# A change to a kernel

A Trainium2 kernel in raw Bass. Each change is traced through the code before it is run; then its result is given, and at the end why.

## The inputs

The reference program's inputs, by name, type and shape:

~~~text
r_dense_t: float32 [512, 256]
ids: int32 [512, 26]
tbl_0: float32 [1000, 64]
tbl_1: float32 [12500, 64]
tbl_2: float32 [1250, 64]
tbl_3: float32 [12500, 64]
tbl_4: float32 [12500, 64]
tbl_5: float32 [125000, 64]
tbl_6: float32 [1000, 64]
tbl_7: float32 [12500, 64]
tbl_8: float32 [1000, 64]
tbl_9: float32 [12500, 64]
tbl_10: float32 [125000, 64]
tbl_11: float32 [1250, 64]
tbl_12: float32 [1250, 64]
tbl_13: float32 [1250, 64]
tbl_14: float32 [1250, 64]
tbl_15: float32 [1000, 64]
tbl_16: float32 [1250, 64]
tbl_17: float32 [12500, 64]
tbl_18: float32 [1000, 64]
tbl_19: float32 [12500, 64]
tbl_20: float32 [12500, 64]
tbl_21: float32 [1000, 64]
tbl_22: float32 [1000, 64]
tbl_23: float32 [125000, 64]
tbl_24: float32 [1000, 64]
tbl_25: float32 [1250, 64]
W_top1: float32 [768, 512]
b_top1: float32 [512]
W_top2: float32 [512, 256]
b_top2: float32 [256]
W_top3: float32 [256, 1]
L0_rec_Wd: float32 [128, 256]
L0_rec_gd: float32 [128]
L0_rec_bd: float32 [128]
L0_rec_Ws: float32 [128, 64]
L0_rec_gs: float32 [128]
L0_rec_bs: float32 [128]
L0_rec_Wsi: float32 [32, 26]
L0_rec_gsi: float32 [32]
L0_rec_bsi: float32 [32]
L0_rec_Wl: float32 [512, 528]
L0_rec_gl: float32 [512]
L0_rec_bl: float32 [512]
~~~

## The kernel

This version passes the check below. Parts that the changes do not touch are left out, as marked.

~~~python
from contextlib import ExitStack
import numpy as np
import concourse.bass as bass
from concourse import mybir
ALU = mybir.AluOpType
ACT = mybir.ActivationFunctionType
AX = mybir.AxisListType
F32 = mybir.dt.float32
I32 = mybir.dt.int32
P = 128
BATCH = 512
TILES = BATCH // P
NT = 26
D = 64
E = 128
PROJ = 32
HALVES = 2
HALF = P // HALVES
GATHERS = HALF * NT // P
BLOCKS = 4
BS = HALF // BLOCKS
MB = HALVES * BS
COLS = BS * PROJ
SLOTS = PROJ + 2
ZC = PROJ + 1
DENSE = 256
DK = DENSE // P
MAXD = 512
DIMS = 384
ZK = DIMS // P
# ... lines 31 to 33 left out
PAIR_CHUNKS = 5
FEATS = PAIR_CHUNKS + 1
AUX = P - PROJ
SX, ONE = AUX - 2, AUX - 1
# ... lines 38 to 55 left out
def columns(widths):
    at, out = 0, {}
    for name, w in widths:
        out[name] = (at, at + w)
        at += w
    return out, at
VEC, VECS = columns([("gs", 1), ("gd", 1), ("bd", 1), ("gl", ZK), ("bl", ZK), ("b1", H1 // P), ("b2", H2 // P),
                     ("w3", H2 // P), ("gi", 5), ("bi", 5), ("gj", 5), ("bj", 5)])
CON, CONS = columns([("ident", P), ("centre", P), ("pick_i", 5 * PROJ), ("pick_j", 5 * PROJ), ("is_x", 5),
                     ("not_x", 5), ("spread", int(SPREAD_AT[-1]))])
def build(nc, table, ids, offsets, dense, consts, vecs, bs_row, wd_t, ws2, wsi_rep, wl_t, w1_t, w2_t, out):
    with ExitStack() as ctx:
        def sb(name, shape, dt=F32):
            return ctx.enter_context(nc.sbuf_tensor(name, shape, dt))
# ... lines 70 to 83 stand in the diff
        gram = sb("gram", [P, P])
        proj_w = sb("proj_w", [P, HALVES, E])
        wsi_raw = sb("wsi_raw", [P, GATHERS, PROJ])
        wsi_mean = sb("wsi_mean", [P, GATHERS])
# ... lines 88 to 94 stand in the diff
        wl = sb("wl", [P, FEATS, MAXD])
        w1 = sb("w1", [P, ZK + DK, H1])
        w2 = sb("w2", [P, H1 // P, H2])
        gj = sb("gj", [P, PAIR_CHUNKS])
        gj0 = sb("gj0", [P, PAIR_CHUNKS])
        bj = sb("bj", [P, PAIR_CHUNKS])
        gij = sb("gij", [P, PAIR_CHUNKS])
# ... lines 102 to 125 stand in the diff
        rstd_p = sb("rstd_p", [E, MB])
        terms = sb("terms", [E, 2, MB, SLOTS])
        pairs = sb("pairs", [P, ZC, PROJ])
        feats = sb("feats", [P, AUX + ZC * PROJ])
        packed = sb("packed", [P, 3, P])
# ... lines 131 to 137 stand in the diff
        h2_t = sb("h2_t", [P, H2 // P, P])
        y_row = sb("y_row", [1, BATCH])
        s_ids, s_con, s_vec, s_ws, s_wsi, s_bs, s_dense, s_wd, s_wl, s_w12, s_out = map(sem, (
# ... lines 141 to 146 stand in the diff
            "s_wsi_mean", "s_wsi_m", "s_wsi_c", "s_spread", "s_shift_ps", "s_shift"))
        s_pair_v, s_aux_ij, s_aux_w, s_wl_aux_ps, s_wl_aux, s_wl_g = map(sem, (
            "s_pair_v", "s_aux_ij", "s_aux_w", "s_wl_aux_ps", "s_wl_aux", "s_wl_g"))
        s_dt_ps, s_dt, s_x_ps, s_x_stats, s_x_mv, s_x_std, s_x_rstd, s_x_n, s_xt_ps, s_xt, s_xs_ps, s_xs = map(sem, (
            "s_dt_ps", "s_dt", "s_x_ps", "s_x_stats", "s_x_mv", "s_x_std", "s_x_rstd", "s_x_n", "s_xt_ps", "s_xt",
# ... lines 152 to 159 stand in the diff
            "s_feats", "s_ft_ps", "s_ft", "s_wide", "s_z_stats", "s_z_mv", "s_z_std", "s_z_rstd", "s_z_n", "s_zt_ps",
            "s_zt"))
        s_h1_ps, s_h1, s_h2_ps, s_h2, s_y_ps, s_y = map(sem, ("s_h1_ps", "s_h1", "s_h2_ps", "s_h2", "s_y_ps", "s_y"))
        def c(name):
            a, b = CON[name]
            return con[:, a:b]
        def v(name, k=0):
            a = VEC[name][0] + k
# ... lines 168 to 173 stand in the diff
            sp.dma_start(ids_raw[:], ids).then_inc(s_ids, 16)
            sp.dma_start(ids_off[:], offsets).then_inc(s_ids, 16)
            sp.dma_start(con[:], consts).then_inc(s_con, 16)
# ... lines 177 to 185 stand in the diff
            sp.wait_ge(s_y, TILES)
            sp.dma_start(out, y_row[:]).then_inc(s_out, 16)
# ... lines 188 to 195 stand in the diff
            pool.memset(feats[:, 0:SX], 0.0).then_inc(s_zeroed, 1)
            pool.memset(feats[:, ONE:ONE + 1], 1.0).then_inc(s_zeroed, 1)
            pool.memset(aux_w[:], 0.0).then_inc(s_zeroed, 1)
            pool.wait_ge(s_idx, 1)
            for t in range(TILES):
                for j in range(BLOCKS):
                    for i in new_gathers(j):
                        for h in range(HALVES):
                            at = (t * HALVES + h) * GATHERS + i
                            pool.indirect_dma_start(
                                emb[:, t, i, h * D:(h + 1) * D], None, table,
                                bass.IndirectOffsetOnAxis(ap=idx[:, at:at + 1], axis=0),
                            ).then_inc(s_rows[t * BLOCKS + j], 16)
        @block.tensor
        def _(pe):
            pe.wait_ge(s_con, 16)
            pe.wait_ge(s_ids_sum, 1)
            n = TILES * HALVES * GATHERS
            pe.transpose(turn_ps[:, 0:n], ids_sum[:], ident[0:n, 0:n]).then_inc(s_ids_t, 1)
            pe.wait_ge(s_ws, 16)
            pe.matmul(gram_ps[:, 0:P], c("centre"), ws_sb[:], start=True, stop=True).then_inc(s_ws_ps, 1)
# ... lines 217 to 262 stand in the diff
            def gram_rows(g):
                pe.wait_ge(s_emb_t, g + 1)
                if g == 0:
                    pe.wait_ge(s_gram, 2)
# ... lines 267 to 273 stand in the diff
                t, j = divmod(g, BLOCKS)
                pe.wait_ge(s_emb_n, g + 1)
                if g == 0:
                    pe.wait_ge(s_spread, len(SPREADS))
                if g:
                    pe.wait_ge(s_spr, g)
                mine = [k for k, s in enumerate(SPREADS) if s[0] == j]
                for k in mine:
                    _, i, lo, n = SPREADS[k]
                    last = pe.matmul(spread_ps[:, lo * PROJ:(lo + n) * PROJ], emb_n[:, t % 2, i, :],
                                     spread[:, SPREAD_AT[k]:SPREAD_AT[k + 1], :], start=(k == mine[0]),
# ... lines 285 to 300 stand in the diff
                    q, b = divmod(m, MB // 4)
                    last = pe.matmul(pair_ps[PROJ * q:PROJ * (q + 1), b * ZC:(b + 1) * ZC],
                                     terms[:, g % 2, m, 2:SLOTS], terms[:, g % 2, m, 0:ZC], start=True, stop=True,
                                     tile_position=(0, PROJ * q))
# ... lines 305 to 312 stand in the diff
                    pe.wait_ge(s_packed, t + 1)
# ... lines 314 to 320 stand in the diff
                if t == 0:
                    pe.wait_ge(s_wl_g, PAIR_CHUNKS)
                    pe.wait_ge(s_wl_aux, 1)
                if t:
                    pe.wait_ge(s_h1, t)
                for k in range(FEATS):
                    last = pe.matmul(wide_ps[:], feats_t[:, k, :], wl[:, k, :], start=(k == 0), stop=(k == FEATS - 1))
# ... lines 328 to 335 stand in the diff
                if t == 0:
                    pe.wait_ge(s_w12, 32)
                for m in range(H1 // P):
                    for k in range(ZK + DK):
                        rhs = z_t[:, k, :] if k < ZK else dense_t[:, t, k - ZK, :]
                        last = pe.matmul(wide_ps[:, m * P:(m + 1) * P], w1[:, k, m * P:(m + 1) * P], rhs,
                                         start=(k == 0), stop=(k == ZK + DK - 1))
# ... lines 343 to 423 stand in the diff
                    act.wait_ge(s_rstd_e, g)
                n = HALVES * len(new_gathers(g % BLOCKS))
                act.activation(std_e[:, 0:n], var_c[:, 0:n], ACT.Sqrt, bias=eps[:]).then_inc(s_std_e, 1)
            def proj_std(g):
                act.wait_ge(s_var_p, g + 1)
                if g:
                    act.wait_ge(s_rstd_p, g)
# ... lines 431 to 444 stand in the diff
                if j == 0 and t:
                    act.wait_ge(s_feats, t)
                n = MB // 4
                act.copy(pairs[:, :, j * n:(j + 1) * n].rearrange("p j b -> p b j"),
                         pair_ps[:, 0:n * ZC].rearrange("p (b j) -> p b j", j=ZC)).then_inc(s_pairs, 1)
            def pack_pairs(t):
# ... lines 451 to 453 left out
                grid = feats[:, P:AUX + ZC * PROJ].rearrange("b (j i) -> b j i", i=PROJ)
                act.copy(packed[:, 0, :].rearrange("b (j i) -> b j i", i=16), grid[:, 8:16, 8:24])
                act.copy(packed[:, 1, :].rearrange("b (j i) -> b j i", i=16), grid[:, 16:24, 16:32])
                act.copy(packed[:, 2, :].rearrange("b (a j i) -> b a j i", a=2, i=8),
                         grid[:, 8:, 24:32].rearrange("b (a j) i -> b a j i", j=8)[:, 0::2]).then_inc(s_packed, 1)
            def copy_feats(t, part):
                act.wait_ge(s_ft_ps, 2 * t + part + 1)
# ... lines 461 to 474 stand in the diff
                act.wait_ge(s_h1_ps, t + 1)
                if t:
                    act.wait_ge(s_h2_ps, t)
                for m in range(H1 // P):
                    last = act.activation(h1_t[:, m, :], wide_ps[:, m * P:(m + 1) * P], ACT.Relu, bias=v("b1", m))
                last.then_inc(s_h1, 1)
            def relu2(t):
                act.wait_ge(s_h2_ps, t + 1)
# ... lines 483 to 527 stand in the diff
            dve.tensor_copy(idx[:], turn_ps[:, 0:TILES * HALVES * GATHERS]).then_inc(s_idx, 1)
            dve.wait_ge(s_vec, 16)
            dve.wait_ge(s_ws_c, 1)
            dve.tensor_scalar(ws_cg[:], ws_c[:], v("gs"), None, ALU.mult).then_inc(s_ws_cg, 1)
            dve.wait_ge(s_wsi, 16)
            dve.tensor_reduce(wsi_mean[:], wsi_raw[:], AX.X, ALU.add).then_inc(s_wsi_mean, 1)
            dve.wait_ge(s_wsi_mean, 1)
            dve.tensor_scalar(wsi_m[:], wsi_mean[:], 1.0 / PROJ, None, ALU.mult).then_inc(s_wsi_m, 1)
            dve.wait_ge(s_wsi_m, 1)
            dve.tensor_tensor(wsi_c[:], wsi_raw[:], wsi_m[:].unsqueeze(2).to_broadcast([P, GATHERS, PROJ]),
                              ALU.subtract).then_inc(s_wsi_c, 1)
            dve.wait_ge(s_con, 16)
            dve.wait_ge(s_wsi_c, 1)
            for k, (_, i, _, n) in enumerate(SPREADS):
                mask = c("spread")[:, SPREAD_AT[k]:SPREAD_AT[k + 1]]
                dve.tensor_tensor(spread[:, SPREAD_AT[k]:SPREAD_AT[k + 1], :],
                                  mask.unsqueeze(2).to_broadcast([P, n, PROJ]),
# ... lines 545 to 587 stand in the diff
                w = len(rows)
                e = emb[:, t, rows[0]:rows[0] + w, :]
                dve.wait_ge(s_gram_rows, g + 1)
                dve.tensor_tensor(prod[:, 0:w * P].rearrange("p (i c) -> p i c", c=P),
                                  gram_ps[:, 0:w * P].rearrange("p (i c) -> p i c", c=P), e, ALU.mult)\
                   .then_inc(s_prod, 1)
                dve.wait_ge(s_prod, g + 1)
                dve.tensor_reduce(var_e[:, 0:2 * w], prod[:, 0:w * P].rearrange("p (n d) -> p n d", d=D), AX.X,
                                  ALU.add).then_inc(s_var_e, 1)
# ... lines 597 to 600 left out
            def normalise_rows(g):
                t, j = divmod(g, BLOCKS)
# ... lines 603 to 606 left out
                dve.reciprocal(rstd_e[:, 0:2 * w], std_e[:, 0:2 * w]).then_inc(s_rstd_e, 1)
                dve.wait_ge(s_rstd_e, g + 1)
                if t >= 2:
                    dve.wait_ge(s_spread_ps, (t - 1) * BLOCKS)
                dve.tensor_tensor(emb_n[:, t % 2, rows[0]:rows[0] + w, :].rearrange("p i (h d) -> p (i h) d", d=D),
# ... lines 612 to 637 stand in the diff
                    dve.wait_ge(s_ft_ps, 2 * t)
                dve.tensor_copy(feats[:, SX:SX + 1], x_sum[:, t:t + 1])
                dve.transpose(feats[:, AUX:AUX + ZC * PROJ], pairs[:].rearrange("p j b -> p (j b)")).then_inc(s_feats, 1)
            def normalise_z(t):
                dve.wait_ge(s_wide, t + 1)
                dve.bn_stats(z_stats[:], wide_ps[:]).then_inc(s_z_stats, 1)
                dve.wait_ge(s_z_stats, t + 1)
# ... lines 645 to 669 stand in the diff
    get = {k: np.asarray(a) for k, a in inputs.items() if not k.startswith("tbl_")}
    a = {"table": np.concatenate(tables, axis=0)}
    first = np.concatenate([[0], np.cumsum([x.shape[0] for x in tables])])[:NT]
    n = TILES * HALVES * GATHERS
    a["ids"] = get["ids"].reshape(n, P)
    a["offsets"] = np.tile(first, BATCH).reshape(n, P).astype(np.float32)
    a["dense"] = get["r_dense_t"].reshape(TILES, 2, BLOCKS, 2, 8, DENSE).transpose(0, 1, 3, 2, 4, 5)\
        .reshape(TILES, P, DENSE)
    a["wd_t"] = get["L0_rec_Wd"].T
    a["ws2"] = np.concatenate([get["L0_rec_Ws"]] * 2, axis=1)
    a["wsi_rep"] = np.tile(get["L0_rec_Wsi"].T, (HALF, 1)).reshape(GATHERS, P, PROJ)
    a["bs_row"] = get["L0_rec_bs"].reshape(1, E)
    chunks = pair_chunks()
    wl_t = get["L0_rec_Wl"].T
    packed = np.zeros((PAIR_CHUNKS, P, MAXD), np.float32)
    con = np.zeros((P, CONS), np.float32)
    vec = np.zeros((P, VECS), np.float32)
    def cols(name, k=0, w=1):
        return slice(CON[name][0] + k * w, CON[name][0] + (k + 1) * w)
# ... lines 689 to 698 left out
        for name, src, at in (("gi", "gsi", i), ("bi", "bsi", i), ("gj", "gsi", np.maximum(j - 1, 0)),
                              ("bj", "bsi", np.maximum(j - 1, 0))):
# ... lines 701 to 708 left out
    for name, src, w in (("gs", "L0_rec_gs", 1), ("gd", "L0_rec_gd", 1), ("bd", "L0_rec_bd", 1),
                         ("gl", "L0_rec_gl", ZK), ("bl", "L0_rec_bl", ZK), ("b1", "b_top1", H1 // P),
                         ("b2", "b_top2", H2 // P), ("w3", "W_top3", H2 // P)):
# ... lines 712 to 732 left out
~~~

## The check

Each version is built for the chip and then run in the instruction-level simulator with its race detector on. The run must end, and the outputs must be finite and agree with the reference within bounds. A version can fail by a data race, a semaphore race, a deadlock, NaN or inf, wrong values, a read of memory that it has not written, or a refusal by the build. The simulator fills memory that was never written with NaN and refuses most reads of bytes that still belong to an earlier tile.

## Change 1, to the kernel above

~~~diff
--- before.py
+++ after.py
@@ -70,14 +70,14 @@
         def sem(name):
             return ctx.enter_context(nc.semaphore(name))
         banks = [ctx.enter_context(nc.psum_tensor(f"bank{i}", [P, 512], F32)) for i in range(8)]
-        turn_ps, gram_ps, spread_ps, proj_a_ps, proj_b_ps, pair_ps, wide_ps, misc_ps = banks
+        turn_ps, gram_ps, spread_ps, wide_ps, pair_ps = banks[0:3] + banks[6:8]
+        proj_ps = banks[3:6]
         con = sb("con", [P, CONS])
         vec = sb("vec", [P, VECS])
         ids_raw = sb("ids_raw", [TILES * HALVES * GATHERS, P], I32)
         ids_off = sb("ids_off", [TILES * HALVES * GATHERS, P])
         ids_sum = sb("ids_sum", [TILES * HALVES * GATHERS, P])
         idx = sb("idx", [P, TILES * HALVES * GATHERS], I32)
-        bs_b = sb("bs_b", [NT, E])
         ws_sb = sb("ws_sb", [E, 2 * D])
         ws_c = sb("ws_c", [E, 2 * D])
         ws_cg = sb("ws_cg", [E, 2 * D])
@@ -88,7 +88,6 @@
         wsi_m = sb("wsi_m", [P, GATHERS])
         wsi_c = sb("wsi_c", [P, GATHERS, PROJ])
         spread = sb("spread", [P, int(SPREAD_AT[-1]), PROJ])
-        shift = sb("shift", [E, PROJ])
         wd = sb("wd", [P, DK, E])
         dense_sb = sb("dense_sb", [P, TILES, DENSE])
         dense_t = sb("dense_t", [P, TILES, DK, P])
@@ -102,24 +101,24 @@
         aux_w = sb("aux_w", [P, PAIR_CHUNKS, P])
         aux_i = sb("aux_i", [P, PAIR_CHUNKS, PROJ])
         aux_j = sb("aux_j", [P, PAIR_CHUNKS, PROJ])
-        ones = sb("ones", [P, 2])
+        ones = sb("ones", [P, P])
         eps = sb("eps", [P, 1])
-        x_stats = sb("x_stats", [P, 6])
-        x_mv = sb("x_mv", [P, 2])
-        x_rstd = sb("x_rstd", [P, 2])
-        x_n = sb("x_n", [P, E])
+        x_stats = sb("x_stats", [P, TILES, 6])
+        x_mv = sb("x_mv", [P, TILES, 2])
+        x_std = sb("x_std", [P, TILES])
+        x_rstd = sb("x_rstd", [P, TILES])
+        x_n = sb("x_n", [P, TILES, E])
         x_t = sb("x_t", [E, TILES, P])
         x_sum = sb("x_sum", [P, TILES])
         emb = sb("emb", [P, TILES, GATHERS, HALVES * D])
-        emb_t = sb("emb_t", [P, 4 * P])
+        emb_t = sb("emb_t", [P, 2, 4 * P])
         prod = sb("prod", [P, 4 * P])
         var_e = sb("var_e", [P, 8])
         var_c = sb("var_c", [P, 8])
         std_e = sb("std_e", [P, 8])
         rstd_e = sb("rstd_e", [P, 8])
         emb_n = sb("emb_n", [P, 2, GATHERS, HALVES * D])
-        spr = sb("spr", [P, COLS])
-        y1 = sb("y1", [E, MB, PROJ])
+        spr = sb("spr", [P, 2, HALVES, COLS])
         sq = sb("sq", [E, MB, PROJ])
         var_p = sb("var_p", [E, MB])
         std_p = sb("std_p", [E, MB])
@@ -131,7 +130,8 @@
         feats_t = sb("feats_t", [P, FEATS, P])
         z_stats = sb("z_stats", [P, 6])
         z_mv = sb("z_mv", [P, 2])
-        z_rstd = sb("z_rstd", [P, 2])
+        z_std_sb = sb("z_std_sb", [P, 1])
+        z_rstd = sb("z_rstd", [P, 1])
         z_n = sb("z_n", [P, DIMS])
         z_t = sb("z_t", [P, ZK, P])
         h1_t = sb("h1_t", [P, H1 // P, P])
@@ -141,6 +141,7 @@
             "s_ids", "s_con", "s_vec", "s_ws", "s_wsi", "s_bs", "s_dense", "s_wd", "s_wl", "s_w12", "s_out"))
         s_rows = [sem(f"s_rows{g}") for g in range(TILES * BLOCKS)]
         s_ids_sum, s_ids_t, s_idx = map(sem, ("s_ids_sum", "s_ids_t", "s_idx"))
+        s_zeroed_w = sem("s_zeroed_w")
         s_zeroed, s_ws_ps, s_ws_c, s_gram_ps, s_gram = map(sem, ("s_zeroed", "s_ws_ps", "s_ws_c", "s_gram_ps", "s_gram"))
         s_ws_cg, s_proj_ps, s_proj_w = map(sem, ("s_ws_cg", "s_proj_ps", "s_proj_w"))
         s_wsi_mean, s_wsi_m, s_wsi_c, s_spread, s_shift_ps, s_shift = map(sem, (
@@ -152,8 +153,8 @@
             "s_xs_ps", "s_xs"))
         s_turn, s_emb_t, s_gram_rows, s_prod, s_var_e, s_var_c, s_std_e, s_rstd_e, s_emb_n = map(sem, (
             "s_turn", "s_emb_t", "s_gram_rows", "s_prod", "s_var_e", "s_var_c", "s_std_e", "s_rstd_e", "s_emb_n"))
-        s_spread_ps, s_spr, s_proj, s_y1, s_sq, s_var_p, s_std_p, s_rstd_p, s_terms, s_pair_ps, s_pairs = map(sem, (
-            "s_spread_ps", "s_spr", "s_proj", "s_y1", "s_sq", "s_var_p", "s_std_p", "s_rstd_p", "s_terms",
+        s_spread_ps, s_spr, s_proj, s_sq, s_var_p, s_std_p, s_rstd_p, s_terms, s_pair_ps, s_pairs = map(sem, (
+            "s_spread_ps", "s_spr", "s_proj", "s_sq", "s_var_p", "s_std_p", "s_rstd_p", "s_terms",
             "s_pair_ps", "s_pairs"))
         s_packed = sem("s_packed")
         s_feats, s_ft_ps, s_ft, s_wide, s_z_stats, s_z_mv, s_z_std, s_z_rstd, s_z_n, s_zt_ps, s_zt = map(sem, (
@@ -168,6 +169,8 @@
             return vec[:, a:a + 1]
         ident = c("ident")
         BLOCKS_ALL = TILES * BLOCKS
+        FINISH = BLOCKS - 1 + 4
+        LAST = BLOCKS * (TILES - 1) + FINISH + 3
         block = ctx.enter_context(nc.Block())
         @block.sync
         def _(sp):
@@ -177,9 +180,11 @@
             sp.dma_start(ws_sb[:], ws2).then_inc(s_ws, 16)
             sp.dma_start(wsi_raw[:], wsi_rep.rearrange("i p c -> p i c")).then_inc(s_wsi, 16)
             sp.dma_start(vec[:], vecs).then_inc(s_vec, 16)
-            sp.dma_start(bs_b[:], bs_row.to_broadcast([NT, E])).then_inc(s_bs, 16)
             sp.dma_start(dense_sb[:], dense.rearrange("t p c -> p t c")).then_inc(s_dense, 16)
             sp.dma_start(wd[:], wd_t.rearrange("(k p) e -> p k e", p=P)).then_inc(s_wd, 16)
+            sp.wait_ge(s_zeroed_w, 4)
+            sp.dma_start(proj_w[D:D + 1, 0, :], bs_row).then_inc(s_bs, 16)
+            sp.dma_start(proj_w[0:1, 1, :], bs_row).then_inc(s_bs, 16)
             sp.dma_start(wl[:, 0:PAIR_CHUNKS, :], wl_t.rearrange("(k p) o -> p k o", p=P)).then_inc(s_wl, 16)
             sp.dma_start(w1[:], w1_t.rearrange("(k p) o -> p k o", p=P)).then_inc(s_w12, 16)
             sp.dma_start(w2[:], w2_t.rearrange("(k p) o -> p k o", p=P)).then_inc(s_w12, 16)
@@ -188,8 +193,6 @@
             sp.wait_ge(s_out, 16)
         @block.gpsimd
         def _(pool):
-            pool.memset(gram[:], 0.0).then_inc(s_zeroed, 1)
-            pool.memset(proj_w[:], 0.0).then_inc(s_zeroed, 1)
             pool.memset(ones[:], 1.0).then_inc(s_zeroed, 1)
             pool.memset(eps[:], EPS).then_inc(s_zeroed, 1)
             pool.memset(terms[:, :, :, 0:1], 1.0).then_inc(s_zeroed, 1)
@@ -217,46 +220,60 @@
             pe.wait_ge(s_ws_c, 1)
             pe.matmul(spread_ps[:, 0:P], ws_c[:], ws_c[:], start=True, stop=True).then_inc(s_gram_ps, 1)
             pe.wait_ge(s_ws_cg, 1)
-            pe.transpose(proj_a_ps[:, 0:P], ws_cg[:], ident).then_inc(s_proj_ps, 1)
-            pe.wait_ge(s_bs, 16)
+            pe.transpose(proj_ps[0][:, 0:P], ws_cg[:], ident).then_inc(s_proj_ps, 1)
+            pe.wait_ge(s_zeroed, 6)
             pe.wait_ge(s_wsi_c, 1)
-            pe.matmul(proj_b_ps[:, 0:PROJ], bs_b[:], wsi_c[0:NT, 0, :], start=True, stop=True).then_inc(s_shift_ps, 1)
+            pe.matmul(pair_ps[:, 0:PROJ], ones[0:NT, :], wsi_c[0:NT, 0, :], start=True, stop=True)\
+              .then_inc(s_shift_ps, 1)
             pe.wait_ge(s_dense, 16)
+            pe.wait_ge(s_proj_w, HALVES)
+            for t in range(TILES):
+                bank, at = proj_ps[1 + t // 2], (t % 2) * DK * P
+                for k in range(DK):
+                    last = pe.transpose(bank[:, at + k * P:at + (k + 1) * P], dense_sb[:, t, k * P:(k + 1) * P], ident)
+                if t % 2:
+                    last.then_inc(s_dt_ps, 1)
             pe.wait_ge(s_wd, 16)
             for t in range(TILES):
-                if t:
-                    pe.wait_ge(s_dt, t)
+                if t % 2 == 0:
+                    pe.wait_ge(s_dt, t // 2 + 1)
                 for k in range(DK):
-                    last = pe.transpose(misc_ps[:, k * P:(k + 1) * P], dense_sb[:, t, k * P:(k + 1) * P], ident)
-                last.then_inc(s_dt_ps, 1)
-                pe.wait_ge(s_dt, t + 1)
-                if t:
-                    pe.wait_ge(s_x_n, t)
-                for k in range(DK):
-                    last = pe.matmul(wide_ps[:, 0:E], dense_t[:, t, k, :], wd[:, k, :],
+                    last = pe.matmul(proj_ps[0][:, t * P:(t + 1) * P], dense_t[:, t, k, :], wd[:, k, :],
                                      start=(k == 0), stop=(k == DK - 1))
                 last.then_inc(s_x_ps, 1)
+            for t in range(TILES):
                 pe.wait_ge(s_x_n, t + 1)
-                if t:
-                    pe.wait_ge(s_xt, t)
-                pe.transpose(pair_ps[:, 0:P], x_n[:], ident).then_inc(s_xt_ps, 1)
-                pe.wait_ge(s_xt, t + 1)
-                if t:
-                    pe.wait_ge(s_xs, t)
-                pe.matmul(wide_ps[:, E:E + 1], x_t[:, t, :], ones[:, 0:1], start=True, stop=True).then_inc(s_xs_ps, 1)
-            pe.wait_ge(s_wl, 16)
-            pe.wait_ge(s_aux_w, 3)
-            pe.wait_ge(s_xs, TILES)
-            for k in range(PAIR_CHUNKS):
-                last = pe.matmul(wide_ps[:], aux_w[:, k, :], wl[:, k, :], start=(k == 0), stop=(k == PAIR_CHUNKS - 1))
-            last.then_inc(s_wl_aux_ps, 1)
+                last = pe.transpose(wide_ps[:, t * P:(t + 1) * P], x_n[:, t, :], ident)
+            last.then_inc(s_xt_ps, 1)
+            def sum_x():
+                pe.wait_ge(s_xt, 1)
+                pe.wait_ge(s_shift, 1)
+                for t in range(TILES):
+                    last = pe.matmul(pair_ps[:, t:t + 1], x_t[:, t, :], ones[:, 0:1], start=True, stop=True)
+                last.then_inc(s_xs_ps, 1)
+            def aux_weights():
+                pe.wait_ge(s_wl, 16)
+                pe.wait_ge(s_aux_w, 3)
+                for k in range(PAIR_CHUNKS):
+                    last = pe.matmul(wide_ps[:], aux_w[:, k, :], wl[:, k, :], start=(k == 0),
+                                     stop=(k == PAIR_CHUNKS - 1))
+                last.then_inc(s_wl_aux_ps, 1)
+            def turn_free(g):
+                pe.wait_ge(s_emb_t, g)
+                t, j = divmod(g - 2 - FINISH, BLOCKS)
+                if t >= 0 and j == 0:
+                    pe.wait_ge(s_ft, 2 * (t + 1))
+                if t >= 0 and j == 2:
+                    pe.wait_ge(s_zt, t + 1)
+                if t >= 0 and j == 3:
+                    pe.wait_ge(s_y, t + 1)
             def turn(g):
                 t, j = divmod(g, BLOCKS)
                 pe.wait_ge(s_rows[g], 16 * HALVES * len(new_gathers(j)))
                 if g == 0:
                     pe.wait_ge(s_idx, 1)
                 if g:
-                    pe.wait_ge(s_emb_t, g)
+                    turn_free(g)
                 for n, i in enumerate(new_gathers(j)):
                     last = pe.transpose(turn_ps[:, n * P:(n + 1) * P], emb[:, t, i, :], ident)
                 last.then_inc(s_turn, 1)
@@ -267,7 +284,7 @@
                 if g:
                     pe.wait_ge(s_prod, g)
                 for n, _ in enumerate(new_gathers(g % BLOCKS)):
-                    last = pe.matmul(gram_ps[:, n * P:(n + 1) * P], emb_t[:, n * P:(n + 1) * P], gram[:],
+                    last = pe.matmul(gram_ps[:, n * P:(n + 1) * P], emb_t[:, g % 2, n * P:(n + 1) * P], gram[:],
                                      start=True, stop=True)
                 last.then_inc(s_gram_rows, 1)
             def spread_rows(g):
@@ -285,16 +302,21 @@
                                      stop=(k == mine[-1]), skip_group_check=True)
                 last.then_inc(s_spread_ps, 1)
             def project(g):
-                pe.wait_ge(s_spr, g + 1)
                 if g == 0:
-                    pe.wait_ge(s_proj_w, HALVES)
-                    pe.wait_ge(s_shift, 1)
-                if g:
-                    pe.wait_ge(s_y1, HALVES * g)
-                for h, bank in enumerate((proj_a_ps, proj_b_ps)):
-                    pe.matmul(bank[:], proj_w[:, h, :], spr[:], start=True, stop=True).then_inc(s_proj, 1)
+                    pe.wait_ge(s_bs, 32)
+                    pe.wait_ge(s_shift, 2 * HALVES)
+                    pe.wait_ge(s_x_n, TILES)
+                for h in range(HALVES):
+                    n = HALVES * g + h
+                    pe.wait_ge(s_spr, n + 1)
+                    if n >= 3:
+                        pe.wait_ge(s_terms, n - 2)
+                    pe.matmul(proj_ps[n % 3][:], proj_w[:, h, :], spr[:, g % 2, h, :], start=True, stop=True)\
+                      .then_inc(s_proj, 1)
             def pair(g):
-                pe.wait_ge(s_terms, g + 1)
+                pe.wait_ge(s_terms, HALVES * (g + 1))
+                if g == 0:
+                    pe.wait_ge(s_xs, 1)
                 if g:
                     pe.wait_ge(s_pairs, g)
                 for m in range(MB):
@@ -305,8 +327,8 @@
                 last.then_inc(s_pair_ps, 1)
             def turn_feats(t, part):
                 pe.wait_ge(s_feats, t + 1)
-                if part == 0 and t:
-                    pe.wait_ge(s_y, t)
+                if part == 0:
+                    pe.wait_ge(s_emb_t, min(4 * t + FINISH + 2, BLOCKS_ALL))
                 if part:
                     pe.wait_ge(s_ft, 2 * t + 1)
                 if part == 0:
@@ -314,7 +336,7 @@
                 parts = [feats[:, P:2 * P], feats[:, 2 * P:3 * P], packed[:, 0, :], packed[:, 1, :], packed[:, 2, :],
                          feats[:, 0:P]]
                 for n, k in enumerate((range(0, 4), range(4, FEATS))[part]):
-                    last = pe.transpose(misc_ps[:, n * P:(n + 1) * P], parts[k], ident)
+                    last = pe.transpose(turn_ps[:, n * P:(n + 1) * P], parts[k], ident)
                 last.then_inc(s_ft_ps, 1)
             def wide(t):
                 pe.wait_ge(s_ft, 2 * (t + 1))
@@ -328,8 +350,10 @@
                 last.then_inc(s_wide, 1)
             def turn_z(t):
                 pe.wait_ge(s_z_n, t + 1)
+                pe.wait_ge(s_emb_t, min(4 * t + FINISH + 4, BLOCKS_ALL))
+                pe.wait_ge(s_ft, 2 * (t + 1))
                 for k in range(ZK):
-                    last = pe.transpose(misc_ps[:, k * P:(k + 1) * P], z_n[:, k * P:(k + 1) * P], ident)
+                    last = pe.transpose(turn_ps[:, k * P:(k + 1) * P], z_n[:, k * P:(k + 1) * P], ident)
                 last.then_inc(s_zt_ps, 1)
             def layer1(t):
                 pe.wait_ge(s_zt, t + 1)
@@ -343,81 +367,97 @@
                 last.then_inc(s_h1_ps, 1)
             def layer2(t):
                 pe.wait_ge(s_h1, t + 1)
+                pe.wait_ge(s_emb_t, min(4 * t + FINISH + 5, BLOCKS_ALL))
+                pe.wait_ge(s_zt, t + 1)
                 for m in range(H2 // P):
                     for k in range(H1 // P):
-                        last = pe.matmul(misc_ps[:, m * P:(m + 1) * P], w2[:, k, m * P:(m + 1) * P], h1_t[:, k, :],
+                        last = pe.matmul(turn_ps[:, m * P:(m + 1) * P], w2[:, k, m * P:(m + 1) * P], h1_t[:, k, :],
                                          start=(k == 0), stop=(k == H1 // P - 1))
                 last.then_inc(s_h2_ps, 1)
             def layer3(t):
                 pe.wait_ge(s_h2, t + 1)
                 for k in range(H2 // P):
-                    last = pe.matmul(misc_ps[0:1, 2 * P:3 * P], v("w3", k), h2_t[:, k, :],
+                    last = pe.matmul(turn_ps[0:1, 2 * P:3 * P], v("w3", k), h2_t[:, k, :],
                                      start=(k == 0), stop=(k == H2 // P - 1))
                 last.then_inc(s_y_ps, 1)
-            for s in range(BLOCKS_ALL + 4):
-                t, j = divmod(s - 6, BLOCKS)
+            turn(0)
+            sum_x()
+            for s in range(LAST + 1):
+                t, j = divmod(s - FINISH, BLOCKS)
                 if s < BLOCKS_ALL:
-                    turn(s)
+                    gram_rows(s)
+                if s + 1 < BLOCKS_ALL:
+                    turn(s + 1)
+                if 0 <= s - 1 < BLOCKS_ALL:
+                    spread_rows(s - 1)
                 if t >= 0 and j == 0:
                     turn_feats(t, 0)
-                if t >= 0 and j == 1:
+                if t >= 0 and j == 2:
                     turn_z(t)
-                if 1 <= s <= BLOCKS_ALL:
-                    spread_rows(s - 1)
+                if t >= 0 and j == 3:
+                    layer2(t)
+                if 0 <= s - 2 < BLOCKS_ALL:
+                    project(s - 2)
+                if s == 3:
+                    aux_weights()
                 if t >= 0 and j == 0:
                     turn_feats(t, 1)
                 if t >= 0 and j == 1:
+                    wide(t)
+                if t >= 0 and j == 2:
                     layer1(t)
-                if s < BLOCKS_ALL:
-                    gram_rows(s)
-                if t >= 0 and j == 1:
-                    layer2(t)
-                if 1 <= s <= BLOCKS_ALL:
-                    project(s - 1)
-                if t >= 0 and j == 0:
-                    wide(t)
-                if t >= 0 and j == 1:
+                if t >= 0 and j == 3:
                     layer3(t)
-                if 2 <= s <= BLOCKS_ALL + 1:
-                    pair(s - 2)
+                if 0 <= s - 3 < BLOCKS_ALL:
+                    pair(s - 3)
         @block.scalar
         def _(act):
             act.wait_ge(s_ws_ps, 1)
             act.copy(ws_c[:], gram_ps[:, 0:P]).then_inc(s_ws_c, 1)
             act.wait_ge(s_gram_ps, 1)
-            act.wait_ge(s_zeroed, 8)
+            act.wait_ge(s_zeroed_w, 4)
             for h in range(HALVES):
                 a = slice(h * D, (h + 1) * D)
                 act.mul(gram[a, a], spread_ps[a, a], 1.0 / E).then_inc(s_gram, 1)
             act.wait_ge(s_proj_ps, 1)
             for h in range(HALVES):
                 a = slice(h * D, (h + 1) * D)
-                act.copy(proj_w[a, h, :], proj_a_ps[a, 0:E]).then_inc(s_proj_w, 1)
+                act.copy(proj_w[a, h, :], proj_ps[0][a, 0:E]).then_inc(s_proj_w, 1)
+            act.wait_ge(s_vec, 16)
+            for n in range(TILES // 2):
+                act.wait_ge(s_dt_ps, n + 1)
+                act.copy(dense_t[:, 2 * n:2 * n + 2, :, :],
+                         proj_ps[1 + n][:].rearrange("p (t k b) -> p t k b", t=2, k=DK)).then_inc(s_dt, 1)
             act.wait_ge(s_shift_ps, 1)
-            act.copy(shift[:], proj_b_ps[:, 0:PROJ]).then_inc(s_shift, 1)
-            act.wait_ge(s_vec, 16)
-            for t in range(TILES):
-                act.wait_ge(s_dt_ps, t + 1)
-                act.copy(dense_t[:, t, :, :], misc_ps[:, 0:DK * P].rearrange("p (k b) -> p k b", b=P)).then_inc(s_dt, 1)
-                act.wait_ge(s_x_mv, t + 1)
-                act.activation(x_rstd[:, 0:1], x_mv[:, 1:2], ACT.Sqrt, bias=eps[:]).then_inc(s_x_std, 1)
-                act.wait_ge(s_xt_ps, t + 1)
-                act.activation(x_t[:, t, :], pair_ps[:, 0:P], ACT.Identity, bias=v("bd"), scale=v("gd")).then_inc(s_xt, 1)
-                act.wait_ge(s_xs_ps, t + 1)
-                act.copy(x_sum[:, t:t + 1], wide_ps[:, E:E + 1]).then_inc(s_xs, 1)
-            act.wait_ge(s_wl_aux_ps, 1)
-            act.copy(wl[:, PAIR_CHUNKS, :], wide_ps[:]).then_inc(s_wl_aux, 1)
+            for h, row in enumerate((D, 0)):
+                for parity in range(2):
+                    act.copy(spr[row:row + 1, parity, h, :].rearrange("o (b p) -> o b p", p=PROJ),
+                             pair_ps[row:row + 1, 0:PROJ].unsqueeze(1).to_broadcast([1, BS, PROJ])).then_inc(s_shift, 1)
+            act.wait_ge(s_zeroed, 6)
+            act.wait_ge(s_x_mv, TILES)
+            act.activation(x_std[:], x_mv[:, :, 1], ACT.Sqrt, bias=eps[:]).then_inc(s_x_std, 1)
+            act.wait_ge(s_xt_ps, 1)
+            act.activation(x_t[:], wide_ps[:].rearrange("e (t b) -> e t b", b=P), ACT.Identity, bias=v("bd"),
+                           scale=v("gd")).then_inc(s_xt, 1)
+            def copy_sums():
+                act.wait_ge(s_xs_ps, 1)
+                act.copy(x_sum[:], pair_ps[:, 0:TILES]).then_inc(s_xs, 1)
+            def copy_aux():
+                act.wait_ge(s_wl_aux_ps, 1)
+                act.copy(wl[:, PAIR_CHUNKS, :], wide_ps[:]).then_inc(s_wl_aux, 1)
             def copy_turned(g):
                 act.wait_ge(s_turn, g + 1)
-                if g:
-                    act.wait_ge(s_gram_rows, g)
+                if g >= 2:
+                    act.wait_ge(s_gram_rows, g - 1)
                 n = len(new_gathers(g % BLOCKS)) * P
-                act.copy(emb_t[:, 0:n], turn_ps[:, 0:n]).then_inc(s_emb_t, 1)
+                act.copy(emb_t[:, g % 2, 0:n], turn_ps[:, 0:n]).then_inc(s_emb_t, 1)
             def copy_spread(g):
                 act.wait_ge(s_spread_ps, g + 1)
-                if g:
-                    act.wait_ge(s_proj, HALVES * g)
-                act.copy(spr[:], spread_ps[:]).then_inc(s_spr, 1)
+                if g >= 2:
+                    act.wait_ge(s_proj, HALVES * (g - 1))
+                for h in range(HALVES):
+                    a = slice(h * D, (h + 1) * D)
+                    act.copy(spr[a, g % 2, h, :], spread_ps[a, :]).then_inc(s_spr, 1)
             def row_std(g):
                 act.wait_ge(s_var_c, g + 1)
                 if g:
@@ -431,14 +471,16 @@
                 act.activation(std_p[:], var_p[:], ACT.Sqrt, bias=eps[:], scale=1.0 / PROJ).then_inc(s_std_p, 1)
             def z_std(t):
                 act.wait_ge(s_z_mv, t + 1)
-                act.activation(z_rstd[:, 0:1], z_mv[:, 1:2], ACT.Sqrt, bias=eps[:]).then_inc(s_z_std, 1)
+                act.activation(z_std_sb[:], z_mv[:, 1:2], ACT.Sqrt, bias=eps[:]).then_inc(s_z_std, 1)
             def squares(g):
                 if g:
                     act.wait_ge(s_var_p, g)
                 for h in range(HALVES):
-                    a = slice(h * BS, (h + 1) * BS)
-                    act.wait_ge(s_y1, HALVES * g + h + 1)
-                    act.activation(sq[:, a, :], y1[:, a, :], ACT.Square).then_inc(s_sq, 1)
+                    n = HALVES * g + h
+                    act.wait_ge(s_proj, n + 1)
+                    act.activation(sq[:, h * BS:(h + 1) * BS, :],
+                                   proj_ps[n % 3][:].rearrange("e (b p) -> e b p", p=PROJ), ACT.Square)\
+                       .then_inc(s_sq, 1)
             def copy_pairs(g):
                 t, j = divmod(g, BLOCKS)
                 act.wait_ge(s_pair_ps, g + 1)
@@ -461,14 +503,14 @@
                 if part == 0 and t:
                     act.wait_ge(s_wide, t)
                 a, b = ((0, 4), (4, FEATS))[part]
-                act.copy(feats_t[:, a:b, :], misc_ps[:, 0:(b - a) * P].rearrange("p (k b) -> p k b", b=P))\
+                act.copy(feats_t[:, a:b, :], turn_ps[:, 0:(b - a) * P].rearrange("p (k b) -> p k b", b=P))\
                    .then_inc(s_ft, 1)
             def scale_z(t):
                 act.wait_ge(s_zt_ps, t + 1)
                 if t:
                     act.wait_ge(s_h1_ps, t)
                 for k in range(ZK):
-                    last = act.activation(z_t[:, k, :], misc_ps[:, k * P:(k + 1) * P], ACT.Identity,
+                    last = act.activation(z_t[:, k, :], turn_ps[:, k * P:(k + 1) * P], ACT.Identity,
                                           bias=v("bl", k), scale=v("gl", k))
                 last.then_inc(s_zt, 1)
             def relu1(t):
@@ -483,45 +525,55 @@
                 if t:
                     act.wait_ge(s_y_ps, t)
                 for m in range(H2 // P):
-                    last = act.activation(h2_t[:, m, :], misc_ps[:, m * P:(m + 1) * P], ACT.Relu, bias=v("b2", m))
+                    last = act.activation(h2_t[:, m, :], turn_ps[:, m * P:(m + 1) * P], ACT.Relu, bias=v("b2", m))
                 last.then_inc(s_h2, 1)
             def copy_y(t):
                 act.wait_ge(s_y_ps, t + 1)
-                src = misc_ps[0:1, 2 * P:3 * P].rearrange("o (h q j b) -> o h j q b", h=2, q=2, j=BLOCKS)
+                src = turn_ps[0:1, 2 * P:3 * P].rearrange("o (h q j b) -> o h j q b", h=2, q=2, j=BLOCKS)
                 dst = y_row[0:1, t * P:(t + 1) * P].rearrange("o (h j q b) -> o h j q b", h=2, q=2, j=BLOCKS)
                 for h in range(2):
                     last = act.copy(dst[:, h], src[:, h])
                 last.then_inc(s_y, 1)
-            for s in range(BLOCKS_ALL + 4):
-                t, j = divmod(s - 6, BLOCKS)
+            copy_turned(0)
+            copy_sums()
+            for s in range(LAST + 1):
+                t, j = divmod(s - FINISH, BLOCKS)
                 if t >= 0 and j == 0:
                     pack_pairs(t)
+                if s + 1 < BLOCKS_ALL:
+                    copy_turned(s + 1)
                 if s < BLOCKS_ALL:
-                    copy_turned(s)
+                    row_std(s)
+                if 0 <= s - 1 < BLOCKS_ALL:
+                    copy_spread(s - 1)
                 if t >= 0 and j == 0:
                     copy_feats(t, 0)
-                if t >= 0 and j == 1:
+                if t >= 0 and j == 2:
                     scale_z(t)
-                if 1 <= s <= BLOCKS_ALL:
-                    copy_spread(s - 1)
+                if t >= 0 and j == 3:
+                    relu2(t)
+                if 0 <= s - 2 < BLOCKS_ALL:
+                    squares(s - 2)
+                if s == 3:
+                    copy_aux()
                 if t >= 0 and j == 0:
                     copy_feats(t, 1)
+                if 0 <= s - 2 < BLOCKS_ALL:
+                    proj_std(s - 2)
                 if t >= 0 and j == 1:
+                    z_std(t)
+                if t >= 0 and j == 2:
                     relu1(t)
-                    relu2(t)
-                if s < BLOCKS_ALL:
-                    row_std(s)
-                if 1 <= s <= BLOCKS_ALL:
-                    squares(s - 1)
-                    proj_std(s - 1)
-                if t >= 0 and j == 1:
+                if t >= 0 and j == 3:
                     copy_y(t)
-                if t >= 0 and j == 0:
-                    z_std(t)
-                if 2 <= s <= BLOCKS_ALL + 1:
-                    copy_pairs(s - 2)
+                if 0 <= s - 3 < BLOCKS_ALL:
+                    copy_pairs(s - 3)
         @block.vector
         def _(dve):
+            dve.memset(gram[:], 0.0).then_inc(s_zeroed_w, 1)
+            dve.memset(proj_w[:], 0.0).then_inc(s_zeroed_w, 1)
+            dve.memset(spr[D:P, :, 0, :], 0.0).then_inc(s_zeroed_w, 1)
+            dve.memset(spr[0:D, :, 1, :], 0.0).then_inc(s_zeroed_w, 1)
             dve.wait_ge(s_ids, 32)
             dve.tensor_tensor(ids_sum[:], ids_raw[:], ids_off[:], ALU.add).then_inc(s_ids_sum, 1)
             dve.wait_ge(s_ids_t, 1)
@@ -545,43 +597,44 @@
                                   wsi_c[:, i:i + 1, :].to_broadcast([P, n, PROJ]), ALU.mult).then_inc(s_spread, 1)
             for t in range(TILES):
                 dve.wait_ge(s_x_ps, t + 1)
-                dve.bn_stats(x_stats[:], wide_ps[:, 0:E]).then_inc(s_x_stats, 1)
+                dve.bn_stats(x_stats[:, t, :], proj_ps[0][:, t * P:(t + 1) * P]).then_inc(s_x_stats, 1)
+            for t in range(TILES):
                 dve.wait_ge(s_x_stats, t + 1)
-                dve.bn_aggr(x_mv[:], x_stats[:]).then_inc(s_x_mv, 1)
-                dve.wait_ge(s_x_mv, t + 1)
-                dve.wait_ge(s_x_std, t + 1)
-                dve.reciprocal(x_rstd[:, 1:2], x_rstd[:, 0:1]).then_inc(s_x_rstd, 1)
-                dve.wait_ge(s_x_rstd, t + 1)
-                if t:
-                    dve.wait_ge(s_xt_ps, t)
-                dve.tensor_scalar(x_n[:], wide_ps[:, 0:E], x_mv[:, 0:1], x_rstd[:, 1:2], ALU.subtract, ALU.mult)\
-                   .then_inc(s_x_n, 1)
-            a, b = VEC["gj"]
-            dve.tensor_tensor(gj0[:], vec[:, a:b], c("not_x"), ALU.mult).then_inc(s_pair_v, 1)
-            a, b = VEC["bj"]
-            dve.tensor_tensor(bj[:], vec[:, a:b], c("not_x"), ALU.mult).then_inc(s_pair_v, 1)
-            dve.wait_ge(s_pair_v, 2)
-            dve.tensor_tensor(gj[:], gj0[:], c("is_x"), ALU.add).then_inc(s_pair_v, 1)
-            dve.wait_ge(s_pair_v, 3)
-            a, b = VEC["gi"]
-            dve.tensor_tensor(gij[:], vec[:, a:b], gj[:], ALU.mult).then_inc(s_pair_v, 1)
-            dve.wait_ge(s_zeroed, 8)
-            for k in range(PAIR_CHUNKS):
-                pick_i = c("pick_i")[:, k * PROJ:(k + 1) * PROJ]
-                pick_j = c("pick_j")[:, k * PROJ:(k + 1) * PROJ]
-                dve.tensor_scalar(aux_i[:, k, :], pick_i, v("gi", k), bj[:, k:k + 1], ALU.mult, ALU.mult)
-                dve.tensor_scalar(aux_j[:, k, :], pick_j, v("bi", k), gj[:, k:k + 1], ALU.mult, ALU.mult)\
-                   .then_inc(s_aux_ij, 1)
-            dve.wait_ge(s_aux_ij, PAIR_CHUNKS)
-            a, b = VEC["bi"]
-            dve.tensor_tensor(aux_w[:, :, AUX:P], aux_i[:], aux_j[:], ALU.add).then_inc(s_aux_w, 1)
-            dve.tensor_tensor(aux_w[:, :, SX], vec[:, a:b], c("is_x"), ALU.mult).then_inc(s_aux_w, 1)
-            dve.scalar_tensor_tensor(aux_w[:, :, ONE], vec[:, a:b], float(E), bj[:], ALU.mult, ALU.mult)\
-               .then_inc(s_aux_w, 1)
-            dve.wait_ge(s_pair_v, 4)
-            dve.wait_ge(s_wl_aux_ps, 1)
-            for k in range(PAIR_CHUNKS):
-                dve.tensor_scalar(wl[:, k, :], wl[:, k, :], gij[:, k:k + 1], None, ALU.mult).then_inc(s_wl_g, 1)
+                dve.bn_aggr(x_mv[:, t, :], x_stats[:, t, :]).then_inc(s_x_mv, 1)
+            dve.wait_ge(s_x_std, 1)
+            dve.reciprocal(x_rstd[:], x_std[:]).then_inc(s_x_rstd, 1)
+            dve.wait_ge(s_x_rstd, 1)
+            for t in range(TILES):
+                dve.tensor_scalar(x_n[:, t, :], proj_ps[0][:, t * P:(t + 1) * P], x_mv[:, t, 0:1], x_rstd[:, t:t + 1],
+                                  ALU.subtract, ALU.mult).then_inc(s_x_n, 1)
+            def pair_weights():
+                a, b = VEC["gj"]
+                dve.tensor_tensor(gj0[:], vec[:, a:b], c("not_x"), ALU.mult).then_inc(s_pair_v, 1)
+                a, b = VEC["bj"]
+                dve.tensor_tensor(bj[:], vec[:, a:b], c("not_x"), ALU.mult).then_inc(s_pair_v, 1)
+                dve.wait_ge(s_pair_v, 2)
+                dve.tensor_tensor(gj[:], gj0[:], c("is_x"), ALU.add).then_inc(s_pair_v, 1)
+                dve.wait_ge(s_pair_v, 3)
+                a, b = VEC["gi"]
+                dve.tensor_tensor(gij[:], vec[:, a:b], gj[:], ALU.mult).then_inc(s_pair_v, 1)
+                dve.wait_ge(s_zeroed, 6)
+                for k in range(PAIR_CHUNKS):
+                    pick_i = c("pick_i")[:, k * PROJ:(k + 1) * PROJ]
+                    pick_j = c("pick_j")[:, k * PROJ:(k + 1) * PROJ]
+                    dve.tensor_scalar(aux_i[:, k, :], pick_i, v("gi", k), bj[:, k:k + 1], ALU.mult, ALU.mult)
+                    dve.tensor_scalar(aux_j[:, k, :], pick_j, v("bi", k), gj[:, k:k + 1], ALU.mult, ALU.mult)\
+                       .then_inc(s_aux_ij, 1)
+                dve.wait_ge(s_aux_ij, PAIR_CHUNKS)
+                a, b = VEC["bi"]
+                dve.tensor_tensor(aux_w[:, :, AUX:P], aux_i[:], aux_j[:], ALU.add).then_inc(s_aux_w, 1)
+                dve.tensor_tensor(aux_w[:, :, SX], vec[:, a:b], c("is_x"), ALU.mult).then_inc(s_aux_w, 1)
+                dve.scalar_tensor_tensor(aux_w[:, :, ONE], vec[:, a:b], float(E), bj[:], ALU.mult, ALU.mult)\
+                   .then_inc(s_aux_w, 1)
+            def scale_wl():
+                dve.wait_ge(s_pair_v, 4)
+                dve.wait_ge(s_wl_aux_ps, 1)
+                for k in range(PAIR_CHUNKS):
+                    dve.tensor_scalar(wl[:, k, :], wl[:, k, :], gij[:, k:k + 1], None, ALU.mult).then_inc(s_wl_g, 1)
             def row_variances(g):
                 t, j = divmod(g, BLOCKS)
                 rows = new_gathers(j)
@@ -612,26 +665,25 @@
                                   e.rearrange("p i (h d) -> p (i h) d", d=D),
                                   rstd_e[:, 0:2 * w].unsqueeze(2).to_broadcast([P, 2 * w, D]), ALU.mult)\
                    .then_inc(s_emb_n, 1)
-            def shift_rows(g):
-                if g:
-                    dve.wait_ge(s_terms, g)
-                for h, bank in enumerate((proj_a_ps, proj_b_ps)):
-                    dve.wait_ge(s_proj, HALVES * g + h + 1)
-                    dve.tensor_tensor(y1[:, h * BS:(h + 1) * BS, :], bank[:].rearrange("e (b p) -> e b p", p=PROJ),
-                                      shift[:].unsqueeze(1).to_broadcast([E, BS, PROJ]), ALU.add).then_inc(s_y1, 1)
             def normalise_proj(g):
                 t, j = divmod(g, BLOCKS)
                 dve.wait_ge(s_sq, HALVES * (g + 1))
                 dve.tensor_reduce(var_p[:], sq[:], AX.X, ALU.add).then_inc(s_var_p, 1)
                 if g >= 2:
                     dve.wait_ge(s_pair_ps, g - 1)
+                if g == 0:
+                    dve.wait_ge(s_xt, 1)
                 x = x_t[:, t, :].rearrange("e (q j b) -> e q j b", q=4, j=BLOCKS)[:, :, j, :]
                 dve.tensor_copy(terms[:, g % 2, :, 1].rearrange("e (q b) -> e q b", q=4), x)
                 dve.wait_ge(s_std_p, g + 1)
                 dve.reciprocal(rstd_p[:], std_p[:]).then_inc(s_rstd_p, 1)
                 dve.wait_ge(s_rstd_p, g + 1)
-                dve.tensor_tensor(terms[:, g % 2, :, 2:SLOTS], y1[:],
-                                  rstd_p[:].unsqueeze(2).to_broadcast([E, MB, PROJ]), ALU.mult).then_inc(s_terms, 1)
+                for h in range(HALVES):
+                    a = slice(h * BS, (h + 1) * BS)
+                    dve.tensor_tensor(terms[:, g % 2, a, 2:SLOTS],
+                                      proj_ps[(HALVES * g + h) % 3][:].rearrange("e (b p) -> e b p", p=PROJ),
+                                      rstd_p[:, a].unsqueeze(2).to_broadcast([E, BS, PROJ]), ALU.mult)\
+                       .then_inc(s_terms, 1)
             def turn_pairs(t):
                 dve.wait_ge(s_pairs, BLOCKS * (t + 1))
                 if t:
@@ -645,25 +697,26 @@
                 dve.bn_aggr(z_mv[:], z_stats[:]).then_inc(s_z_mv, 1)
                 dve.wait_ge(s_z_mv, t + 1)
                 dve.wait_ge(s_z_std, t + 1)
-                dve.reciprocal(z_rstd[:, 1:2], z_rstd[:, 0:1]).then_inc(s_z_rstd, 1)
+                dve.reciprocal(z_rstd[:], z_std_sb[:]).then_inc(s_z_rstd, 1)
                 dve.wait_ge(s_z_rstd, t + 1)
                 if t:
                     dve.wait_ge(s_zt_ps, t)
-                dve.tensor_scalar(z_n[:], wide_ps[:, 0:DIMS], z_mv[:, 0:1], z_rstd[:, 1:2], ALU.subtract, ALU.mult)\
+                dve.tensor_scalar(z_n[:], wide_ps[:, 0:DIMS], z_mv[:, 0:1], z_rstd[:], ALU.subtract, ALU.mult)\
                    .then_inc(s_z_n, 1)
-            for s in range(BLOCKS_ALL + 4):
-                t, j = divmod(s - 6, BLOCKS)
+            for s in range(LAST + 1):
+                t, j = divmod(s - FINISH, BLOCKS)
                 if t >= 0 and j == 0:
                     turn_pairs(t)
                 if s < BLOCKS_ALL:
                     row_variances(s)
-                if 1 <= s <= BLOCKS_ALL:
-                    shift_rows(s - 1)
-                if s < BLOCKS_ALL:
                     normalise_rows(s)
-                if 1 <= s <= BLOCKS_ALL:
-                    normalise_proj(s - 1)
-                if t >= 0 and j == 0:
+                if s == 1:
+                    pair_weights()
+                if 0 <= s - 2 < BLOCKS_ALL:
+                    normalise_proj(s - 2)
+                if s == 4:
+                    scale_wl()
+                if t >= 0 and j == 1:
                     normalise_z(t)
 def layout(inputs):
     tables = [np.asarray(inputs[f"tbl_{k}"]) for k in range(NT)]
~~~

### Trace

1. The diff, in order.
 - Banks: `misc_ps` goes; `proj_ps = banks[3:6]`, `wide_ps, pair_ps` from banks 6 and 7; `bs_b` goes.
 - `shift` and `y1` go; `ones` becomes [P, P]; `x_stats`, `x_mv`, `x_n` gain a tile axis; `x_std` is new; `emb_t` gets 2 slots; `spr` becomes [P, 2, HALVES, COLS].
 - `z_std_sb` is new; semaphore `s_zeroed_w` is new and `s_y1` goes.
 - `FINISH = 7`, `LAST = 12 + 7 + 3 = 22`.
 - Sync: the bias goes by DMA into row D of `proj_w[:, 0]` and row 0 of `proj_w[:, 1]`. Two Pool memsets go.
 - PE: the prologue is batched; `turn_free` is new; `gram_rows` reads `emb_t[:, g % 2]`; `project` rotates over three banks; the tail moves to `turn_ps`; the step loop is new.
 - ACT: the shift is written into `spr`; `copy_spread` is split into two copies; `squares` reads PSUM; new loop.
 - DVE: four memsets; the x statistics are batched; `shift_rows` goes; `terms` are written in two halves; new loop.

2. Do the zeroing counts still agree? Pool keeps `ones`, `eps`, `terms`, two on `feats`, and `aux_w`: six increments, matching `wait_ge(s_zeroed, 6)`. DVE has four on `s_zeroed_w`, matching `wait_ge(s_zeroed_w, 4)` on SP and ACT. Both agree.

3. Who writes the bias row of `proj_w`? `memset(proj_w)` comes first, then SP's DMAs into row 64 of half 0 and row 0 of half 1. ACT copies `proj_w[a, h, :]` to rows 0:64 of half 0 and 64:128 of half 1, which are disjoint. `project(0)` waits `s_bs` at 32, the full count of two DMAs. The dense transposes earlier on PE waited `s_proj_w`. The bytes are covered.

4. Who writes the matching rows of `spr`? The memset zeroes rows 64:128 of half 0 and 0:64 of half 1. ACT, after `s_zeroed_w` 4, puts the shift in row 64 and row 0 for both parities, four increments; `project(0)` waits `s_shift` at `2 * HALVES` = 4. `copy_spread` writes `spr[a, g % 2, h, :]`, the other rows. The shift source is `ones[0:NT, :]` against `wsi_c[0:NT, 0, :]`, giving the column sums in each row, so bias times column sum is the old product. Values hold.

5. Can `sum_x` overwrite `pair_ps` while ACT still copies the shift? It waits `s_shift` at only 1, but also `s_xt` at 1. The `x_t` activation is issued after the four shift copies on ACT, whose queue the Trainium skill's PSUM page calls strict FIFO. `pair(0)` then waits `s_xs` 1. The `s_xt` wait covers it.

6. The x prologue shares one bank. PE writes `proj_ps[0][:, t * P:(t + 1) * P]` and increments `s_x_ps` per tile. DVE starts `bn_stats` on tile 0 at `s_x_ps` 1. Between the matmuls of t = 0 and t = 1 PE has no wait at all (`if t % 2 == 0` only). So can PE write columns 128:256 of bank 3 while DVE reads 0:128? Nothing orders the two. The columns differ, but the Trainium skill's PSUM page says that two engines on one bank and quadrant at once raise a collision even at disjoint columns. This stays open as a possible bank conflict, dependent on timing if DVE is still at its `spread` products.

7. Rotation of `proj_ps`. n = 3 (g = 1, h = 1) writes bank 0 of the three and waits `s_terms` at 1, which is the h = 0 write of g = 0, the last reader of n = 0. `squares` read it earlier, and `s_terms` 1 follows `s_sq` 2 and `s_std_p`. n = 4 waits 2. A middle n = 17 waits 15. Per-half counts agree; `pair` waits `HALVES * (g + 1)`.

8. `spr` readers and writers, now two increments per g. `project` waits `s_spr` at n + 1: g = 0 waits 1 and 2, g = 1 waits 3 and 4. `copy_spread(g)` for g = 2 waits `s_proj` at 2, both reads of parity 0. Those closed.

9. The other user of `s_spr` is `spread_rows`, whose lines are unchanged: `if g:` / `pe.wait_ge(s_spr, g)`. It guards the reuse of the single bank `spread_ps`. Before, one copy per g gave one increment, so g meant "copy g − 1 finished". Now `copy_spread` ends each half with `.then_inc(s_spr, 1)`, so that meaning needs 2g.
 - g = 1: waits 1, met by the first half of `copy_spread(0)`. The copy of `spread_ps[64:128, :]` may still be running.
 - g = 2: waits 2, met by `copy_spread(0)` alone. Neither half of `copy_spread(1)` need have begun.
 - g = 15: waits 15, met by half 0 of `copy_spread(7)`, while copy 14 is the one that must be finished.

10. Does another wait order it? Take g = 2, run by PE at s = 3.
 - `gram_rows(3)` waits `s_emb_t` 4, from `copy_turned(3)`, which ACT issues at s = 2 before `copy_spread(1)`. No cover.
 - `turn(4)` waits `s_emb_t` 4: the same.
 - `spread_rows(2)` waits `s_emb_n` 3. That comes from DVE's `normalise_rows(2)`, which consumes `row_std(2)`. ACT's s = 2 order is `copy_turned(3)`, `row_std(2)`, `copy_spread(1)`, so `row_std(2)` precedes the copy and does not wait for it.
 - PE's earlier `project(0)` at s = 2 waited `s_spr` 2 only; `project(1)`, which would wait 4, comes at s = 3 after `spread_rows(2)`.
 - DVE's `normalise_proj(0)` at s = 2 follows `normalise_rows(2)` and cannot supply an edge to it.
 So PE's matmuls into `spread_ps` and ACT's read of the same bytes have no path between them. The lines left out near 603 belong to `normalise_rows`; for them to close this they would need a wait on the copy, and no printed increment other than `s_spr` or `s_proj` stands for it.

11. Remaining places. `emb_t` slots: `copy_turned(g)` waits `s_gram_rows` g − 1, the last read of that parity. `turn_ps` tail: `turn_feats(0, 0)` waits `s_emb_t` at 9, and at s = 7 PE has just issued `turn(8)`, whose copy ACT issues as `copy_turned(8)` before `copy_feats(0, 0)`; no cycle. `turn(9)` waits `s_ft` 2 through `turn_free` (9 − 2 − 7 = 0), and part 1 is issued at s = 7 before it. `layer3(0)` at s = 10 precedes `turn(12)`, which waits `s_y` 1. These hold, and the last step is `LAST` = 22 = 7 + 12 + 3, so tile 3 finishes.

12. Weighing: the stale count in `spread_rows` leaves a write after read on `spread_ps` unordered from g = 1 on, on the same bytes, whatever the timing. Step 6 is a second, earlier but schedule-dependent conflict of the same kind. No deadlock appears, and `s_spr` has one incrementing engine in order, so it is not a semaphore race. The forecast is a data race on PSUM.

Verdict before the run: it fails with a data race (chance of passing: 4 in 100).

### Result

The version failed with a data race.

~~~text
PsumBankConflict: PSUM bank conflict (core 0): DVE READ(bank3) and the earlier PE WRITE(bank3) both use PSUM bank 3, partitions 0-31, and nothing orders them: the earlier instruction is PE instruction #21 and engine DVE is only synchronized with PE instructions through #15.
Prior Instruction I-424 :  PE Matmult out=[dt.float32@bank3_set+384:[[512, 128], [1, 128]]] in=[dt.float32@wd_set+128:[[256, 128], [1, 128]], dt.float32@dense_t_set+896:[[1024, 128], [1, 128]]] start_tensor_calc=False stop_tensor_calc=True tile_size=(128, 128) tile_position=(0, 0)  update:S[s_x_ps]++1
Current Instruction I-2096 : DVE BNStats wait:S[s_x_ps]>=1 out=[dt.float32@x_stats_set:[[24, 128], [1, 6]]] in=[dt.float32@bank3_set:[[512, 128], [1, 128]]]  update:S[s_x_stats]++1
~~~

## Trying a fix

Step 6 found it: PE #21, at bank3 offset 384, is the last matmul of tile 3, while `s_x_ps` >= 1 covers PE only through #15, tile 0. `bn_stats` must wait for all `TILES`. Step 9's stale `s_spr` count in `spread_rows` needs `HALVES * g`.

~~~diff
--- before.py
+++ after.py
@@ -294,5 +294,5 @@
                     pe.wait_ge(s_spread, len(SPREADS))
                 if g:
-                    pe.wait_ge(s_spr, g)
+                    pe.wait_ge(s_spr, HALVES * g)
                 mine = [k for k, s in enumerate(SPREADS) if s[0] == j]
                 for k in mine:
@@ -597,5 +597,5 @@
                                   wsi_c[:, i:i + 1, :].to_broadcast([P, n, PROJ]), ALU.mult).then_inc(s_spread, 1)
             for t in range(TILES):
-                dve.wait_ge(s_x_ps, t + 1)
+                dve.wait_ge(s_x_ps, TILES)
                 dve.bn_stats(x_stats[:, t, :], proj_ps[0][:, t * P:(t + 1) * P]).then_inc(s_x_stats, 1)
             for t in range(TILES):
~~~

PE's four x groups wait on no DVE statistic, so waiting for all of them closes no cycle, and `project(0)` already waits for `s_x_n`. Copy g − 1 is issued on ACT without needing `spread_rows(g)`, so the doubled count is reachable. The main remaining risk is a hidden fault. The other bank handovers recount correctly. Chance of passing: 82 in 100.

The patched version passed the check.

The run confirms that the two new waits together pass the check; it tested neither hunk alone, so the one on `s_spr` is not proven by it, and the patched version was not run on a chip. The patch cures the fault. It gives up the overlap of the first `bn_stats` with later tiles' x matmuls, which was the conflict itself, and keeps the shared bank and the split copy. No other printed place needs mending.

## Why change 1 failed

The deciding rule comes from the message and the PSUM page of the Trainium skill: a TensorE write and a VectorE read in one bank × quadrant must be ordered even at disjoint columns. By that page an overlap on a chip raises `PSUM_COLLISION` and mostly returns wrong data; whether these two overlap is timing, not run.

The earlier kernel shared one bank too, `wide_ps`, but `pe.wait_ge(s_x_n, t)` held each tile's matmuls until DVE had read the tile before.

The trace in hindsight. Step 6 reached the reported fault, but the final step put `spread_ps` first. False in step 12: "schedule-dependent conflict", ranked below `spread_ps`. For the check, nothing orders the pair on any schedule, as with `spread_ps`; only actual overlap on a chip depends on timing. This closes step 6's open doubt.

The second fault of steps 9 and 10 follows from the printed lines, unless a left-out line of `normalise_rows` orders the pair, but the failing run did not report it. The patched version lacks it, since it waits `HALVES * g`. Step 10's "no printed increment other than `s_spr` or `s_proj` stands for it" is too strong: at s = 2 ACT issues `squares(0)`, which increments `s_sq`, after `copy_spread(1)`, so by step 5's FIFO argument a left-out wait on `s_sq` would also cover the copy. Step 12's "unordered from g = 1 on" is too wide. By the same argument g = 15, which step 9 lists, is ordered by another wait: at s = 15 PE's `turn_feats(2, 1)` waits `s_ft` 5, which comes from `copy_feats(2, 0)`, issued on ACT after `copy_spread(14)`. No such printed wait covers g = 1 or g = 2, so the stale count still leaves a fault there.

To carry over. When a change batches several tiles' matmuls into one PSUM bank, check that every write to that bank is ordered with every read of it by another engine in the same quadrant, not only where the columns meet. Either the reader waits for the writes, as in the patch, or the later writes wait for the reader, as in the earlier kernel. When a copy is split into two increments, recount every wait on that semaphore, including unchanged ones.
